# Pacing of the scatter DMAs that move token rows to their expert slots, on the GpSimd queue

A Trainium2 kernel in raw Bass, reviewed for correctness before it was run.

## The reference

~~~python
import numpy as np
import jax
import jax.numpy as jnp
def _softmax(x, axis=-1):
    return jax.nn.softmax(x, axis=axis)
def _gelu(x):
    return jax.nn.gelu(x, approximate=True)
def _silu(x):
    return jax.nn.silu(x)
def _sigmoid(x):
    return jax.nn.sigmoid(x)
def _layernorm(x, axis=-1, eps=1e-05):
    m = jnp.mean(x, axis=axis, keepdims=True)
    v = jnp.var(x, axis=axis, keepdims=True)
    return (x - m) / jnp.sqrt(v + eps)
def _scatter_add(tgt, idx, src, axis=0):
    return tgt.at[idx].add(src)
def _segment_sum(src, seg, n):
    return jax.ops.segment_sum(src, seg, n)
kernel_name = 'mk_prb_d1_jaxref_r8_0222c1'
def setup_inputs(seed: int=0):
    np.random.seed(seed)
    _w = jnp.asarray
    def _L0_attn_setup():
        import jax, jax.numpy as jnp
        import numpy as np
        D_MODEL = 256
        N_HEADS = 16
        HEAD_DIM = D_MODEL // N_HEADS
        NEG_BIG = -1e+30
        key = jax.random.key(seed)
        ks = jax.random.split(key, 9)
        B, T = (2, 256)
        s_in = 1.0 / np.sqrt(D_MODEL)
        s_hd = 1.0 / np.sqrt(D_MODEL)
        return {'q_input': jax.random.normal(ks[0], (B, T, D_MODEL), dtype=jnp.float32), 'Wq': jax.random.normal(ks[1], (D_MODEL, D_MODEL), dtype=jnp.float32) * s_in, 'bq': jnp.zeros((D_MODEL,), dtype=jnp.float32), 'Wk': jax.random.normal(ks[2], (HEAD_DIM, D_MODEL), dtype=jnp.float32) * s_in, 'bk': jnp.zeros((HEAD_DIM,), dtype=jnp.float32), 'Wv': jax.random.normal(ks[3], (HEAD_DIM, D_MODEL), dtype=jnp.float32) * s_in, 'bv': jnp.zeros((HEAD_DIM,), dtype=jnp.float32), 'Wo': jax.random.normal(ks[4], (D_MODEL, D_MODEL), dtype=jnp.float32) * s_hd, 'bo': jnp.zeros((D_MODEL,), dtype=jnp.float32)}
    _L0_attn_in = _L0_attn_setup()
    def _L0_ffn_setup():
        import jax, jax.numpy as jnp
        import numpy as np
        H = 256
        M = 176
        E = 32
        TOPK = 6
        G = 8
        TOPK_G = 4
        SH = 2
        B, S = (1, 128)
        key = jax.random.key(seed)
        ks = jax.random.split(key, 9)
        sc = 0.02
        return {'x': jax.random.normal(ks[0], (B, S, H), dtype=jnp.float32), 'w_router': jax.random.normal(ks[1], (H, E), dtype=jnp.float32) * sc, 'corr_bias': jax.random.normal(ks[2], (E,), dtype=jnp.float32) * 0.1, 'gate_w': jax.random.normal(ks[3], (E, H, M), dtype=jnp.float32) * sc, 'up_w': jax.random.normal(ks[4], (E, H, M), dtype=jnp.float32) * sc, 'down_w': jax.random.normal(ks[5], (E, M, H), dtype=jnp.float32) * sc, 'sh_gate_w': jax.random.normal(ks[6], (H, M * SH), dtype=jnp.float32) * sc, 'sh_up_w': jax.random.normal(ks[7], (H, M * SH), dtype=jnp.float32) * sc, 'sh_down_w': jax.random.normal(ks[8], (M * SH, H), dtype=jnp.float32) * sc}
    _L0_ffn_in = _L0_ffn_setup()
    _d = {'L0_attn_q_input': _L0_attn_in['q_input'], 'L0_attn_Wq': _L0_attn_in['Wq'], 'L0_attn_bq': _L0_attn_in['bq'], 'L0_attn_Wk': _L0_attn_in['Wk'], 'L0_attn_bk': _L0_attn_in['bk'], 'L0_attn_Wv': _L0_attn_in['Wv'], 'L0_attn_bv': _L0_attn_in['bv'], 'L0_attn_Wo': _L0_attn_in['Wo'], 'L0_attn_bo': _L0_attn_in['bo'], 'L0_ffn_w_router': _L0_ffn_in['w_router'], 'L0_ffn_corr_bias': _L0_ffn_in['corr_bias'], 'L0_ffn_gate_w': _L0_ffn_in['gate_w'], 'L0_ffn_up_w': _L0_ffn_in['up_w'], 'L0_ffn_down_w': _L0_ffn_in['down_w'], 'L0_ffn_sh_gate_w': _L0_ffn_in['sh_gate_w'], 'L0_ffn_sh_up_w': _L0_ffn_in['sh_up_w'], 'L0_ffn_sh_down_w': _L0_ffn_in['sh_down_w']}
    _x0 = _d['L0_attn_q_input']
    _d['L0_attn_q_input'] = jax.random.normal(jax.random.fold_in(jax.random.key(seed), 1), (4, 512, 256), dtype=_x0.dtype)
    del _x0
    return _d
def reference(L0_attn_q_input, L0_attn_Wq, L0_attn_bq, L0_attn_Wk, L0_attn_bk, L0_attn_Wv, L0_attn_bv, L0_attn_Wo, L0_attn_bo, L0_ffn_w_router, L0_ffn_corr_bias, L0_ffn_gate_w, L0_ffn_up_w, L0_ffn_down_w, L0_ffn_sh_gate_w, L0_ffn_sh_up_w, L0_ffn_sh_down_w):
    def _L0_attn_ref(q_input, Wq, bq, Wk, bk, Wv, bv, Wo, bo):
        import jax, jax.numpy as jnp
        import numpy as np
        D_MODEL = 256
        N_HEADS = 16
        HEAD_DIM = D_MODEL // N_HEADS
        NEG_BIG = -1e+30
        B, T, _ = q_input.shape
        scale = 1.0 / np.sqrt(HEAD_DIM)
        q = (q_input @ Wq.T + bq).reshape(B, T, N_HEADS, HEAD_DIM).transpose(0, 2, 1, 3)
        k = q_input @ Wk.T + bk
        v = q_input @ Wv.T + bv
        pos = jnp.arange(T)
        mask = pos[None, :] < pos[:, None]
        scores = jnp.einsum('bhtd,bsd->bhts', q, k) * scale
        scores = jnp.where(mask[None, None, :, :], scores, NEG_BIG)
        attn = jax.nn.softmax(scores, axis=-1)
        row_valid = jnp.any(mask, axis=-1)
        attn = attn * row_valid[None, None, :, None].astype(attn.dtype)
        out = jnp.einsum('bhts,bsd->bhtd', attn, v)
        out = out.transpose(0, 2, 1, 3).reshape(B, T, D_MODEL)
        out = out @ Wo.T + bo
        return out
    def _L0_ffn_ref(x, w_router, corr_bias, gate_w, up_w, down_w, sh_gate_w, sh_up_w, sh_down_w):
        import jax, jax.numpy as jnp
        import numpy as np
        H = 256
        M = 176
        E = 32
        TOPK = 6
        G = 8
        TOPK_G = 4
        SH = 2
        B, S = (1, 128)
        b, s, h = x.shape
        xf = x.reshape(-1, h)
        T = xf.shape[0]
        logits = xf @ w_router
        scores = jax.nn.sigmoid(logits)
        sfc = scores + corr_bias
        grp = sfc.reshape(T, G, E // G)
        top2, _ = jax.lax.top_k(grp, 2)
        group_scores = top2.sum(-1)
        _, gidx = jax.lax.top_k(group_scores, TOPK_G)
        group_mask = jax.nn.one_hot(gidx, G, dtype=jnp.float32).sum(axis=1) > 0
        score_mask = jnp.repeat(group_mask, E // G, axis=1)
        masked = jnp.where(score_mask, sfc, -jnp.inf)
        _, topk_idx = jax.lax.top_k(masked, TOPK)
        topk_w = jnp.take_along_axis(scores, topk_idx, axis=1)
        combine = jnp.zeros((T, E), dtype=x.dtype).at[jnp.arange(T)[:, None], topk_idx].add(topk_w)
        g = jnp.einsum('th,ehm->etm', xf, gate_w)
        u = jnp.einsum('th,ehm->etm', xf, up_w)
        eo = jnp.einsum('etm,emh->eth', jax.nn.silu(g) * u, down_w)
        routed = jnp.einsum('te,eth->th', combine, eo)
        shared = jax.nn.silu(xf @ sh_gate_w) * (xf @ sh_up_w) @ sh_down_w
        return (routed + shared).reshape(b, s, h)
    x = L0_attn_q_input
    xn = _layernorm(x, axis=-1)
    x = x + _L0_attn_ref(xn, L0_attn_Wq, L0_attn_bq, L0_attn_Wk, L0_attn_bk, L0_attn_Wv, L0_attn_bv, L0_attn_Wo, L0_attn_bo) + _L0_ffn_ref(xn, L0_ffn_w_router, L0_ffn_corr_bias, L0_ffn_gate_w, L0_ffn_up_w, L0_ffn_down_w, L0_ffn_sh_gate_w, L0_ffn_sh_up_w, L0_ffn_sh_down_w)
    return x
_drawn_inputs = setup_inputs
def setup_inputs(seed=0):
    import zlib
    import numpy as np
    out = dict(_drawn_inputs(seed))
    spreads = {'L0_attn_bq': (0.0, 0.594),
     'L0_attn_bk': (0.0, 0.8),
     'L0_attn_bv': (0.0, 0.1),
     'L0_attn_bo': (0.0, 0.1)}
    factors = {'L0_ffn_w_router': 4.273,
     'L0_ffn_corr_bias': 3.63,
     'L0_ffn_gate_w': 3.04,
     'L0_ffn_up_w': 3.011,
     'L0_ffn_down_w': 3.015,
     'L0_ffn_sh_gate_w': 2.975,
     'L0_ffn_sh_up_w': 2.924,
     'L0_ffn_sh_down_w': 2.929}
    for name, (base, spread) in spreads.items():
        noise = np.random.default_rng([zlib.crc32(name.encode()), seed]).standard_normal(out[name].shape)
        drawn = base * np.exp(spread * noise) if base else spread * noise
        out[name] = jnp.asarray(drawn.astype(out[name].dtype))
    for name, factor in factors.items():
        out[name] = (out[name] * factor).astype(out[name].dtype)
    return out
~~~

## The kernel before

This version passed the check below.

Parts that the change does not touch are left out, as marked.

~~~python
from contextlib import ExitStack
import numpy as np
import concourse.bass as bass
from concourse import mybir
F32 = mybir.dt.float32
BF16 = mybir.dt.bfloat16
F16 = mybir.dt.float16
U32 = mybir.dt.uint32
I32 = mybir.dt.int32
ALU = mybir.AluOpType
ACT = mybir.ActivationFunctionType
AX = mybir.AxisListType.X
P = 128
B, T, D = 4, 512, 256
NTOK = B * T
NT = NTOK // P
IT = T // P
KC = D // P
SUB = 2
SR = P // SUB
NH, HD = 16, 16
E, M = 32, 176
MR = M - P
G, GE = 8, 4
TOPK = 6
K0 = 64
VRK = K0 + HD
LAST = 2
NPB = 3
NOB = 5
WCOL = KC * 2 * M + 2 * D
GU = KC * 2 * M
NSLOT = ((NTOK * TOPK) // SR + E - 1 + SUB - 1) // SUB
FULL = NTOK + P
RS = 4
ROUNDS = NSLOT // RS
assert NSLOT % RS == 0
TOKEN = D + E
ROW = TOKEN + 4
HUGE = 3e38
BIG = 1e30
EPS = 1e-5
SCALE = 0.25
ST_GROUP = 4
NG = NH // ST_GROUP
NPX = 4
NXN = 8
NY = 6
NST = 4
S_BANKS, O_BANK, X_BANK = (4, 5), 6, 7
HEADS_SUM = 8
QP, KP = (0, 0, 1, 1, 0, 2), (0, 1, 0, 1, 2, 0)
X_CUTS = ((0, 2), (2, 4), (4, 8), (8, 12), (12, 16))
SH = ((0, P), (P, P), (2 * P, 2 * M - 2 * P))
DIES = ((18, 21), (21, 25), (25, 27), (27, 30), (30, 31), (31, 32))
NPAD = 4
EARLY_ROUTING, EARLY_CLEARS = 10, 18
CLEARED = (NSLOT + NPAD - 1) // NPAD
COPIED = 4
ZEROED = NTOK // (NPAD * P)
INITS = COPIED + SUB * 2 + 2 * (SUB - 1) * ZEROED + IT
NIX = 3
NCP = 2
PIECES = 8
TAIL_ORDER = (0, 1, 3, 2)
ROUND = float(1 << 23)
class Once:
    def __init__(self, eng):
        self.eng, self.top = eng, {}
    def wait_ge(self, sem, value):
        if value > self.top.get(id(sem), 0):
            self.top[id(sem)] = value
            self.eng.wait_ge(sem, value)
class Chain:
    def __init__(self, sem):
        self.sem, self.n = sem, 0
    def mark(self, ins):
        ins.then_inc(self.sem, 1)
        self.n += 1
        return self.n
class Plan:
    def __init__(self):
        self.steps, self.nth, self.kinds = [], {}, {}
        self.used, self.last_of = {}, [None] * 8
        self.count = [0] * 9
        self.before = {}
    def add(self, kind, *args):
        self.kinds[kind] = self.kinds.get(kind, 0) + 1
        self.nth[(kind, *args)] = self.kinds[kind]
        self.steps.append((kind, *args))
    def bank(self, key, *banks, speaker=None):
        self.before[key] = [u for u in dict.fromkeys(self.last_of[k] for k in banks) if u]
        speaker = banks[0] if speaker is None else speaker
        self.count[speaker] += 1
        self.used[key] = (speaker, self.count[speaker])
        for k in banks:
            self.last_of[k] = self.used[key]
def merged(a, b):
    out, j = [], 0
    for i, f in enumerate(a):
        out.append(f)
        upto = len(b) * (i + 1) // len(a)
        out += b[j:upto]
        j = upto
    return out
def proj_steps(*units):
    out = []
    for i in range(len(units) + 2):
        out += [(f"proj{n + 1}", *units[i - n]) for n in range(3) if 0 <= i - n < len(units)]
    return out
def max_steps(b):
    if b == 0:
        return [("maxu", b, i, h0, nh, 2) for i, nh in enumerate((4, 2, 1, 1)) for h0 in range(0, NH, nh * 2)]
    return [("maxu", b, i, h0, nh, 1) for g in range(NG) for i, nh in enumerate((4, 2, 1, 1))
            for h0 in range(g * ST_GROUP, (g + 1) * ST_GROUP, nh)]
def gate_steps(b):
    out = []
    for c in range(len(SH)):
        out += [("gate", b, c), *([("gated", b, c - 1)] if c else []), ("up", b, c)]
    return out + [("gated", b, len(SH) - 1)]
def send_steps(t0, t1):
    out = []
    for t in range(t0, t1):
        out += [("fetch", u) for u in (range(4) if t == 0 else [t + 3]) if u < NT]
        out += [("send", t, k) for k in range(TOPK)]
    return out
def load_steps(e0, e1):
    return [("load", e) for e in range(e0, e1)]
def attend_steps(streams):
    out, late, due = [], None, []
    for b in range(B):
        place, done = 0, [0] * len(streams[b])
        def filler():
            nonlocal place
            place += 1
            for n, (p0, p1, steps) in enumerate(streams[b]):
                upto = max(0, min(len(steps), -(-len(steps) * (place - p0) // (p1 - p0))))
                out.extend(steps[done[n]:upto])
                done[n] = max(done[n], upto)
        for g in range(NG):
            for j in range(IT):
                for half in range(2 if T - j * P > 256 else 1):
                    out.append(("S", b, g, j, half))
                    if half == 0:
                        filler()
                filler()
                out.extend(due[0] if due else [])
                due = due[1:]
                if late is not None:
                    out.append(("PV", *late))
                    if late[2] == IT - 1:
                        due = [[("heads", *late[:2])], []]
                        if late[1] == NG - 1:
                            due += [[("attT", late[0], 0)], [("attT", late[0], 1)]]
                filler()
                late = (b, g, j)
            if b + 2 < B:
                out.append(("stack", b + 2, g))
        assert done == [len(s) for _, _, s in streams[b]], (b, done)
    return out + [("PV", *late)]
def slots_of(j):
    return range(RS * j, RS * (j + 1))
def round_of(j):
    a, b = 2 * j, 2 * j + 1
    gated = [("turn_gated", a), ("turn_gated", b)]
    if j == 0:
        return [("turn", 2), ("turn", 3)] + gated
    if j == ROUNDS - 1:
        return [("gate_up", a), ("down", j - 1), ("gate_up", b)] + gated + [("down", j)]
    return [("gate_up", a), ("gate_up", b), ("down", j - 1), ("turn", a + 2), ("turn", b + 2)] + gated
def make_plan():
    steps = [("stats", 0), ("stats", 1), ("norm", 0), ("rows_act", 0), ("stats", 2), ("norm", 1), ("rows_act", 1),
             ("stats", 3)]
    first = [(0, KC), (0, 0), (0, 1)]
    steps += [("proj1", *u) for u in first] + [("norm", 2), ("norm", 3), ("rows", 2), ("rows", 3), ("stats", 4), ("stats", 5)]
    steps += [("proj2", *u) for u in first] + [("gate", 0, 0), ("up", 0, 0), ("norm", 4), ("rows", 4), ("stats", 6)]
    steps += [("proj3", *u) for u in first] + [("stack", 0, 0), ("gate", 0, 1), ("up", 0, 1), ("norm", 5), ("rows", 5)]
    steps += [("stats", 7), ("norm", 6), ("rows", 6), ("norm", 7), ("rows", 7), ("gated", 0, 0), ("gated", 0, 1), ("masks",)]
    steps += [("gate", 0, 2), ("up", 0, 2), ("values", 0), ("gated", 0, 2)]
    steps += proj_steps((1, KC), (1, 0), (1, 1)) + [("values", 1), ("stack", 1, 0)]
    clears = [("clear", n) for n in range(CLEARED)]
    routing = [*[("groups", n) for n in range(3)], ("group_max",), *[("gtop", n) for n in range(4)], ("rmask",),
               *[("mtop", n) for n in range(4)], ("combine",), ("totals",), ("ranks",), ("offsets",), ("slot_experts",),
               *[("places", n) for n in range(6)]]
    steps += gate_steps(1)[:7]
    early = proj_steps((2, KC), (3, KC)) + [("values", 2), ("values", 3), ("sigmoid",)]
    later = gate_steps(1)[7:] + proj_steps((2, 0), (2, 1)) + gate_steps(2) + proj_steps((3, 0), (3, 1))
    others = early + merged(later, routing[:EARLY_ROUTING])
    steps += merged(merged(max_steps(0), others), clears[:EARLY_CLEARS])
    last = gate_steps(3)
    steps += [("clamp", 0)] + last[:2] + [last[3], ("mrows", 0), last[2], ("max_out", 0)] + last[4:] + [("warm",)]
    sends = send_steps(0, NT)
    third = len(sends) * 2 // 5
    streams = [
        [(0, 36, max_steps(1) + [("clamp", 1)]), (37, 38, [("mrows", 1)]), (39, 40, [("max_out", 1)]), (1, 42, routing[EARLY_ROUTING:]),
         (2, 36, merged(merged(clears[EARLY_CLEARS:], [("copy", n) for n in range(COPIED)]),
                        [("zero", n) for n in range(2 * ZEROED)]))],
        [(0, 36, max_steps(2) + [("clamp", 2)]), (37, 38, [("mrows", 2)]), (39, 40, [("max_out", 2)]), (14, 46, [("down", 0, i) for i in range(IT)]),
         (3, 48, sends[:third]), (8, 48, load_steps(0, DIES[0][0]))],
        [(0, 36, max_steps(3) + [("clamp", 3)]), (37, 38, [("mrows", 3)]), (39, 40, [("max_out", 3)]), (14, 40, [("down", 1, i) for i in range(IT)]),
         (0, 48, sends[third:2 * third]), (43, 44, load_steps(*DIES[0]))],
        [(14, 26, [("down", 2, i) for i in range(IT)]), (0, 28, sends[2 * third:]), (1, 2, load_steps(*DIES[1])),
         (14, 15, load_steps(*DIES[2])), (27, 28, load_steps(*DIES[3])), (35, 36, load_steps(*DIES[4])),
         (16, 17, [("spread",)]), (20, 21, [("experts",)]), (38, 39, [("first_rows",)]), (46, 47, load_steps(*DIES[5]))],
    ]
    steps += attend_steps(streams)
    steps += [("sa", 0), ("heads", B - 1, NG - 1), ("sa", 1), *[("sb", i) for i in range(RS)],
              ("attT", B - 1, 0), ("attT", B - 1, 1)]
    plan = Plan()
    scores = maxes = singles = firsts = 0
    for kind, *a in steps:
        plan.add(kind, *a)
        if kind == "norm":
            for t in (2 * a[0], 2 * a[0] + 1):
                plan.bank(("norm", t), t % (4 if t < 8 else 2))
        elif kind in ("proj1", "values", "gate", "up"):
            plan.bank(("proj" if kind == "proj1" else kind, *a), 4 + firsts % 4)
            firsts += 1
        elif kind == "maxu" and a[0] == 0:
            plan.bank(("maxu", *a), 2 * (maxes % 2), 2 * (maxes % 2) + 1)
            maxes += 1
        elif kind == "sa":
            plan.bank((kind, *a), a[0] % 2)
        elif kind == "sb":
            plan.bank((kind, *a), (2, 3, 0, 1)[a[0]])
        elif kind in ("maxu", "down", "attT", "totals", "ranks", "experts"):
            plan.bank((kind, *a), S_BANKS[singles % 2])
            singles += 1
# ... lines 229 to 250 left out
def build(nc, x, first, proj, tables, shared, sdn, wts, out):
    plan = make_plan()
    nth, used, before = plan.nth, plan.used, plan.before
    with ExitStack() as ctx:
        def sb(name, shape, dt=F32):
            return ctx.enter_context(nc.sbuf_tensor(name, shape, dt))
        def sbv(name, shape, dt=F32):
            return sb(name, shape, dt)[tuple(slice(None) for _ in shape)]
        def sem(name):
            return ctx.enter_context(nc.semaphore(name))
# ... lines 261 to 296 left out
        posu = sbv("posu", [P, NT, 8], U32)
        stage = sbv("stage", [P, NST, ROW])
        v_sb = sbv("v_sb", [P, NT, 2 * HD])
        mx = sbv("mx", [P, 2, NH, IT])
# ... lines 301 to 397 left out
        bank = ctx.enter_context(nc.psum_tensor("bank", [P, 8, 512], F32))
        rows_d = nc.dram_tensor("rows_d", [NTOK, ROW], F32).ap()
        q_d = nc.dram_tensor("q_d", [B, 3, D, T], BF16).ap()
        k_d = nc.dram_tensor("k_d", [B, 3, HD, T], BF16).ap()
        xg_d = nc.dram_tensor("xg_d", [CLEARED * NPAD * P, ROW], F32).ap()
        acc_d = [nc.dram_tensor(f"acc_d{i}", [SUB * FULL, D], F32).ap() for i in range(2)]
# ... lines 404 to 412 left out
        part_in = sems("part_in", 2 * PIECES)
        fetched, sent = sems("fetched", NST), sems("sent", NST)
        second_gu_done, second_dn_done, second_rest_done, first_done, weight_done, scaled_done = [
            sem(n) for n in ("second_gu_done", "second_dn_done", "second_rest_done", "first_done", "weight_done", "scaled_done")]
# ... lines 417 to 469 left out
        def sync_program(eng):
# ... lines 471 to 504 left out
            def fetch(t):
                if t == 0:
                    w.wait_ge(comb_out, 16)
                    for i in range(4):
                        w.wait_ge(row_out[i], 32)
                w.wait_ge(sent[t % NST], 16 * TOPK * (t // NST))
                eng.dma_start(stage[:, t % NST, :], rows_d[t * P:(t + 1) * P, :]).then_inc(fetched[t % NST], 16)
            def load(n):
                if n == 0:
# ... lines 514 to 534 left out
            def load_rows(j):
                if j == 0:
                    for n in range(NST):
                        w.wait_ge(sent[n], 16 * TOPK * NT // NST)
                elif j == 1:
                    w.wait_ge(pv_done, B * NG * IT)
# ... lines 541 to 797 left out
        def vector_program(eng):
# ... lines 799 to 935 left out
            def places(n):
                k6 = slice(0, TOPK)
                if 1 <= n < 5:
                    w.wait_ge(places_ready, 1)
# ... lines 940 to 997 left out
            def second_down(i):
                if i == 2:
                    k, n = used["attT", B - 1, 1]
                    w.wait_ge(filled[k], n)
                if i >= RS:
                    downs_done(w, i // RS - 1)
                eng.tensor_copy(second_dn[i % RS], weights[:, bass.ds(second[i] * WCOL + GU, D)]).then_inc(second_dn_done, 1)
            def second_down_rest(i):
                if i == 0:
                    w.wait_ge(max_in[1], 96)
                    k, n = used["S", B - 1, NG - 1, IT - 1, 0]
                    w.wait_ge(filled[k], n)
                if i >= RS:
                    downs_done(w, i // RS - 1)
                rows = slice(i % 2 * SR, i % 2 * SR + MR)
                eng.tensor_copy(second_rest[i % RS], weights[rows, bass.ds(second[i] * WCOL + GU + D, D)]
                                ).then_inc(second_rest_done, 1)
            for kind, *a in plan.steps:
                if kind == "stats":
                    statistics(*a)
                elif kind == "norm":
                    normalize(*a)
                elif kind == "proj2" and sub_by[tuple(a)] == "dve":
                    split_rest(*a)
                elif kind == "proj3" and sub_by[tuple(a)] == "dve":
                    split_low(*a)
                elif kind == "values":
                    values(*a)
                elif kind == "maxu":
                    maximum(*a)
                elif kind == "clamp":
                    clamp(*a)
                elif kind == "mrows":
                    max_parts(*a)
                elif kind == "heads":
                    heads(*a)
                elif kind == "group_max":
                    w.wait_ge(pairs_ready, 6)
                    own.mark(eng.tensor_reduce(gsum[:, :, 0:G], pairs.rearrange("p k t g -> p t g k"), AX, ALU.max))
                elif kind == "gtop":
                    w.wait_ge(dve_step, own.n)
                    top(gsum, gsel, gtop_done, *a)
                elif kind == "mtop":
                    w.wait_ge(masked_ready, 1)
                    top(masked, picked, mtop_done, *a)
                elif kind == "totals":
                    counts()
                elif kind == "ranks":
                    ranks()
                elif kind == "offsets":
                    w.wait_ge(below_ready, 1)
                    eng.tensor_reduce(offs, cmp_a, AX, ALU.add).then_inc(below_done, 1)
                elif kind == "slot_experts":
                    slot_experts()
                elif kind == "places":
                    places(*a)
                elif kind == "spread":
                    spread_experts()
                elif kind == "experts":
                    expert_numbers()
                elif kind == "masks":
                    constants_ready()
                    token_numbers()
                elif kind == "gated":
                    gated(*a)
                elif kind == "down":
                    with_bias(*a)
                elif kind == "sa" and a[0] < 2:
                    second_gate_up(*a)
                elif kind == "sb":
                    second_gate_up(a[0] + 2)
                    slot_gated(*a)
            for j in range(ROUNDS):
                early = j == ROUNDS - 1
                for i in slots_of(j)[0:2] if early else slots_of(j) if j else ():
                    if i + 2 < NSLOT:
                        second_gate_up(i + 2)
                    slot_gated(i)
                round_weights(j)
                for i in slots_of(j):
                    second_down(i)
                for i in slots_of(j):
                    second_down_rest(i)
                for i in slots_of(j)[2:4] if early else ():
                    slot_gated(i)
            def add_parts(a, h):
                w.wait_ge(part_in[a * PIECES + h // (a + 1) * (a + 1)], 16 * SUB)
                return eng.tensor_tensor(part_of(a, 0)[:, piece(h)], part_of(a, 0)[:, piece(h)], part_of(a, 1)[:, piece(h)], ALU.add)
            for h in range(PIECES):
                own.mark(add_parts(1, h))
                if TAIL_ORDER[h // 2] == B - 1:
                    k, n = used["tail", h % 2]
                    w.wait_ge(filled[k], n)
                    w.wait_ge(dve_step, own.n)
                    own.mark(eng.tensor_tensor(part_of(1, 0)[:, piece(h)], part_of(1, 0)[:, piece(h)], bank[:, k, :], ALU.add))
            for h in range(PIECES):
                own.mark(add_parts(0, h))
                w.wait_ge(dve_step, own.n)
                eng.tensor_tensor(part_of(0, 0)[:, piece(h)], part_of(0, 0)[:, piece(h)], part_of(1, 0)[:, piece(h)],
                                  ALU.add).then_inc(merged_done, 1)
        def gpsimd_program(eng):
            w, own = Once(eng), Chain(pool_step)
            eng.memset(half_neg, -0.5).then_inc(pool_ready, 1)
            for v, value in ((v_sb, 1.0), (sfc, HUGE), (masked, HUGE), (gsum, HUGE), (comb_flat, 0.0)):
                eng.memset(v, value).then_inc(pool_ready, 1)
            def deviations(g):
                ts = slice(2 * g, 2 * g + 2)
                w.wait_ge(stats_done, g + 1)
                own.mark(eng.tensor_scalar(rstd[:, ts], mv[:, ts, 1], EPS, None, ALU.add))
                w.wait_ge(pool_ready, 1)
                w.wait_ge(pool_step, own.n)
                eng.tensor_tensor(rstd[:, ts], rstd[:, ts], half_neg[:, ts], ALU.pow).then_inc(rstd_done, 1)
            def split_rest(b, c):
                i, u = qk_nth[b, c] % NPB, qk_nth[b, c]
                w.wait_ge(high_done, u + 1)
                eng.tensor_tensor(q32[:, i, :], q32[:, i, :], parts_sb[:, i, 0, :],
                                  ALU.subtract).then_inc(rest_done["pool"], 1)
            def split_low(b, c):
                i, u = qk_nth[b, c] % NPB, qk_nth[b, c]
                w.wait_ge(mid_done, u + 1)
                eng.tensor_tensor(parts_sb[:, i, 2, :], q32[:, i, :], parts_sb[:, i, 1, :],
                                  ALU.subtract).then_inc(low_done["pool"], 1)
            def group_pairs(n):
                if n == 0:
                    w.wait_ge(sigmoid_done, 1)
                    w.wait_ge(proj_in, 16)
                    w.wait_ge(pool_ready, 6)
                    own.mark(eng.tensor_tensor(sfc[:, :, 0:E], scores, cb_sb.unsqueeze(1).to_broadcast([P, NT, E]), ALU.add))
                    w.wait_ge(pool_step, own.n)
                for i, (a, c) in enumerate((((0, 1), (0, 2)), ((0, 3), (1, 2)), ((1, 3), (2, 3)))[n]):
                    eng.tensor_tensor(pairs[:, 2 * n + i], grp[:, :, :, a], grp[:, :, :, c], ALU.add).then_inc(pairs_ready, 1)
            def group_mask():
                w.wait_ge(gtop_done, 4)
                own.mark(eng.tensor_scalar(gsel[:, :, 0:G], gsel[:, :, 0:G], HUGE, None, ALU.is_ge))
                w.wait_ge(pool_step, own.n)
                own.mark(eng.tensor_scalar(gsel[:, :, 0:G], gsel[:, :, 0:G], -1.0, BIG, ALU.add, ALU.mult))
                w.wait_ge(pool_step, own.n)
                eng.tensor_tensor(masked[:, :, 0:E].rearrange("p t (g k) -> p t g k", k=GE), grp,
                                  gsel[:, :, 0:G].unsqueeze(3).to_broadcast([P, NT, G, GE]), ALU.add).then_inc(masked_ready, 1)
            def combine():
                w.wait_ge(mtop_done, 4)
                own.mark(eng.tensor_scalar(sel, picked[:, :, 0:E], HUGE, None, ALU.is_ge))
                w.wait_ge(pool_step, own.n)
                eng.tensor_copy(selb, sel).then_inc(selb_ready, 1)
                eng.tensor_tensor(comb[:, :, 0:E], sel, scores, ALU.mult).then_inc(comb_ready, 1)
            def offsets():
                w.wait_ge(ntile_done, 1)
                eng.tensor_tensor(cmp_a, ltri_sb, ntile.unsqueeze(1).to_broadcast([P, E, E]), ALU.mult).then_inc(below_ready, 1)
                w.wait_ge(below_done, 1)
                eng.tensor_tensor(ends, offs, ntile, ALU.add).then_inc(ends_ready, 1)
                eng.tensor_scalar(offs, offs, float(SR), 1.0, ALU.mult, ALU.add).then_inc(offs_ready, 1)
            def places():
                k, n = used["ranks",]
                w.wait_ge(emptied[k], n)
                w.wait_ge(offs_ready, 1)
                own.mark(eng.tensor_tensor(pos, pos, offs.unsqueeze(1).to_broadcast([P, NT, E]), ALU.add))
                w.wait_ge(pool_step, own.n)
                eng.tensor_tensor(pos, pos, sel, ALU.mult).then_inc(places_ready, 1)
            pace = 0
            def send(t, k):
                if t == 0 and k == 0:
                    w.wait_ge(cleared, 16 * CLEARED)
                    w.wait_ge(places_done, 1)
                w.wait_ge(fetched[t % NST], 16 * (t // NST + 1))
                w.wait_ge(pv_done, pace)
                eng.indirect_dma_start(
                    out=xg_d[:, :], out_offset=bass.IndirectOffsetOnAxis(ap=posu[:, t, k:k + 1], axis=0),
                    in_=stage[:, t % NST, :], in_offset=None).then_inc(sent[t % NST], 16)
            for kind, *a in plan.steps:
                if kind == "stats":
                    if a[0] == 1:
                        deviations(0)
                        w.wait_ge(proj_in, 16)
                        eng.tensor_scalar(bq_sb, bq_sb, SCALE, None, ALU.mult).then_inc(bias_ready, 1)
                    if a[0]:
                        deviations(*a)
                elif kind == "proj2" and sub_by[tuple(a)] == "pool":
                    split_rest(*a)
                elif kind == "proj3" and sub_by[tuple(a)] == "pool":
                    split_low(*a)
                elif kind == "groups":
                    group_pairs(*a)
                elif kind == "rmask":
                    group_mask()
                elif kind == "combine":
                    combine()
                elif kind == "offsets":
                    offsets()
                elif kind == "places" and a[0] == 0:
                    places()
                elif kind == "send":
                    send(*a)
                elif kind == "PV":
                    pace = nth[kind, *a]
            def add(i):
                a, y = acc_of(i), i % NY
                if i < 2:
                    w.wait_ge(init_in, 16 * INITS)
                if i == 0:
                    for t in range((B - 1) * IT):
                        w.wait_ge(stored[t % NOB], 16 * (t // NOB + 1))
                j = slot_before(i)
                if j is not None:
                    w.wait_ge(added[j % NY], 16 * (j // NY + 1))
                w.wait_ge(scaled_done, i + 1)
                eng.indirect_dma_start(
                    out=acc_d[a][:, :], out_offset=bass.IndirectOffsetOnAxis(ap=index[:, i // RS % NIX, i % RS:i % RS + 1], axis=0),
                    in_=ys[y], in_offset=None, compute_op=ALU.add).then_inc(added[y], 16)
            for i in range(NSLOT):
                add(i)
        def tensor_program(eng):
            w = Once(eng)
            def turn_tokens(g):
                w.wait_ge(first_in, 16)
                for t in (2 * g, 2 * g + 1):
                    k, n = used["norm", t]
                    for k2, n2 in before["norm", t]:
                        w.wait_ge(emptied[k2], n2)
                    w.wait_ge(norm_done, t + 1)
                    for c in range(KC):
                        ins = eng.transpose(bank[:, k, c * P:(c + 1) * P], xn[:, t % NXN, c * P:(c + 1) * P], id_sb)
                    ins.then_inc(filled[k], 1)
            def project(b, c):
                k, n = used["proj", b, c]
                rows, r0 = (P, 0) if c < KC else (HD, K0)
                for k2, n2 in before["proj", b, c]:
                    w.wait_ge(emptied[k2], n2)
                w.wait_ge(proj_in, 16)
                for t in range(b * IT, b * IT + IT):
                    k2, n2 = used["norm", t]
                    w.wait_ge(emptied[k2], n2)
                for i in range(KC):
                    wt = wq_sb[:, i, c * P:(c + 1) * P] if c < KC else wvrk_sb[:, i, :]
                    ins = eng.matmul(bank[0:r0 + rows, k, :], wt, xnT[:, i, b * T:(b + 1) * T],
                                     start=(i == 0), stop=(i == KC - 1))
                ins.then_inc(filled[k], 1)
            def turn_values(b):
                k, n = used["values", b]
                for k2, n2 in before["values", b]:
                    w.wait_ge(emptied[k2], n2)
                k2, n2 = used["proj", b, KC]
                w.wait_ge(emptied[k2], n2)
                for i in range(IT):
                    ins = eng.transpose(bank[:, k, i * (HD + E):(i + 1) * (HD + E)],
                                        vr_sb[0:HD + E, b % 2, i * P:(i + 1) * P], id_sb[0:HD + E, 0:HD + E])
                ins.then_inc(filled[k], 1)
            def scores_by_row(b, i, h0, nh, pair):
                key = ("maxu", b, i, h0, nh, pair)
                k, n = used[key]
                wide = (i + 1) * P
                w.wait_ge(stacked[b][0], 16 * 12)
                if b >= 2 and h0 >= ST_GROUP:
                    w.wait_ge(stacked[b][h0 // ST_GROUP], 16 * 6)
                w.wait_ge(mask_ready, 1)
                for k2, n2 in before[key]:
                    w.wait_ge(emptied[k2], n2)
                for p in range(pair):
                    for h in range(nh):
                        eng.matmul(bank[:, k + p, h * wide:(h + 1) * wide],
                                   qs[b % 2][0:96, h0 + p * nh + h, i * P:(i + 1) * P], ks[b % 3][0:96, 0:wide],
                                   start=True, stop=True, skip_group_check=True)
                        ins = eng.matmul(bank[:, k + p, (h + 1) * wide - P:(h + 1) * wide], mask_sb[:, 0, :],
                                         mask_sb[:, 1, :], start=False, stop=True, skip_group_check=True)
                ins.then_inc(filled[k], 1)
            def turn_max(b):
                k, n = used["mrows", b]
                for k2, n2 in before["mrows", b]:
                    w.wait_ge(emptied[k2], n2)
                w.wait_ge(clamp_done, b + 1)
                eng.transpose(bank[0:NH * IT, k, 0:P], mx[:, b % 2].rearrange("p h i -> p (h i)"),
                              id_sb).then_inc(filled[k], 1)
            def scores_by_key(b, g, j, half):
                k, n = used["S", b, g, j, half]
                heads, per = heads_of(j, half)
                c0, wide = j * P, T - j * P
                w.wait_ge(dve_ready, 3)
                w.wait_ge(max_in[b % 2], 48 * (b // 2 + 1))
                for k2, n2 in before["S", b, g, j, half]:
                    w.wait_ge(emptied[k2], n2)
                for p in range(2):
                    for m in range(per):
                        h = g * ST_GROUP + heads[p * per + m]
                        eng.matmul(bank[:, k + p, m * wide:(m + 1) * wide], ks[b % 3][0:99, c0:c0 + P],
                                   qs[b % 2][0:99, h, c0:T], start=True, stop=True, skip_group_check=True)
                        ins = eng.matmul(bank[:, k + p, m * wide:m * wide + P], mask_sb[:, 0, :], mask_sb[:, 2, :],
                                         start=False, stop=True, skip_group_check=True)
                ins.then_inc(filled[k], 1)
            def weigh_values(b, g, j):
                c0, wide = j * P, T - j * P
                w.wait_ge(values_done, b + 1)
                if j == 0:
                    for k2, n2 in before["O", b, g]:
                        w.wait_ge(emptied[k2], n2)
                for h in range(ST_GROUP):
                    half = h // 2 if wide > 256 else 0
                    heads, per = heads_of(j, half)
                    k2, n2 = used["S", b, g, j, half]
                    at = heads.index(h)
                    w.wait_ge(emptied[k2], n2)
                    ins = eng.matmul(bank[32 * h:32 * h + 32, O_BANK, c0:T], v_sb[:, b * IT + j, :],
                                     pexp_of(b, px_of[b, g, j, half])[:, at // per, at % per * wide:(at % per + 1) * wide],
                                     start=(j == 0), stop=True, skip_group_check=True)
                ins.then_inc(pv_done, 1)
            def turn_heads(b, g):
                k, n = used["heads", b, g]
                k2, n2 = used["O", b, g]
                for k3, n3 in before["heads", b, g]:
                    w.wait_ge(emptied[k3], n3)
                w.wait_ge(emptied[k2], n2)
                for i in range(IT):
                    ins = eng.transpose(bank[:, k, i * P:(i + 1) * P], o_sb[b][:, g % 2, i * P:(i + 1) * P], id_sb)
                ins.then_inc(filled[k], 1)
            def turn_attention(b, half):
                k, n = used["attT", b, half]
                for k2, n2 in before["attT", b, half]:
                    w.wait_ge(emptied[k2], n2)
                k2, n2 = used["heads", b, NG - 1]
                w.wait_ge(emptied[k2], n2)
                for i in range(2 * half, 2 * half + 2):
                    for c in range(KC):
                        ins = eng.transpose(bank[:, k, ((i % 2) * KC + c) * P:((i % 2) * KC + c + 1) * P],
                                            att[b][:, i, c * P:(c + 1) * P], id_sb)
                ins.then_inc(filled[k], 1)
            def totals():
                k, n = used["totals",]
                for k2, n2 in before["totals",]:
                    w.wait_ge(emptied[k2], n2)
                w.wait_ge(selb_ready, 1)
                eng.matmul(bank[:, k, :], mask_sb[:, 4, :], selb2, start=True, stop=True).then_inc(filled[k], 1)
            def ranks():
                k, n = used["ranks",]
# ... lines 1329 to 1529 left out
def kernel(**inputs):
# ... lines 1531 to 1542 left out
    arrays = dict(
        x=a["q_input"].reshape(NTOK, D),
        first=side_by_side(c["ident"], c["col"]),
        proj=side_by_side(chunked(a["Wq"].reshape(NH, HD, D).transpose(1, 0, 2).reshape(D, D).T, KC),
# ... lines 1547 to 1549 left out
                          np.tile(a["bk"], P // HD), rows(a["bv"]), rows(a["corr_bias"])),
# ... lines 1551 to 1556 left out
    args = [nc.dram_tensor(k, v.shape, mybir.dt.from_np(v.dtype), kind="ExternalInput").ap()
            for k, v in arrays.items()]
    y = nc.dram_tensor("out_y", (NTOK, D), F32, kind="ExternalOutput").ap()
# ... lines 1560 to 1563 left out
~~~

## The change

The change bounds how many indirect row scatters are outstanding at once. Before it issues scatter number `TOPK * t + k`, GpSimd waits until the one `IN_FLIGHT = 3` places earlier has completed, using that tile's existing `sent` semaphore. This keeps the DMA rings from filling with scattered rows, so the expert loads and attention transfers that share the engines get through sooner. Data, indices and destinations stay as they were.

~~~diff
--- before.py
+++ after.py
@@ -59,8 +59,9 @@
 COPIED = 4
 ZEROED = NTOK // (NPAD * P)
 INITS = COPIED + SUB * 2 + 2 * (SUB - 1) * ZEROED + IT
 NIX = 3
+IN_FLIGHT = 3
 NCP = 2
 PIECES = 8
 TAIL_ORDER = (0, 1, 3, 2)
 ROUND = float(1 << 23)
@@ -1159,8 +1160,11 @@
                     w.wait_ge(cleared, 16 * CLEARED)
                     w.wait_ge(places_done, 1)
                 w.wait_ge(fetched[t % NST], 16 * (t // NST + 1))
                 w.wait_ge(pv_done, pace)
+                n = TOPK * t + k - IN_FLIGHT
+                if n >= 0:
+                    w.wait_ge(sent[n // TOPK % NST], 16 * (n // TOPK // NST * TOPK + n % TOPK + 1))
                 eng.indirect_dma_start(
                     out=xg_d[:, :], out_offset=bass.IndirectOffsetOnAxis(ap=posu[:, t, k:k + 1], axis=0),
                     in_=stage[:, t % NST, :], in_offset=None).then_inc(sent[t % NST], 16)
             for kind, *a in plan.steps:
~~~

## The check

The check is the build for the chip, then a run in the instruction-level simulator with its race detector on. The run must end, and the outputs must be finite and agree with the reference within bounds. The ways it can end:

A. it passes
B. a data race: two accesses to the same memory (SBUF, PSUM or DRAM) that nothing orders, a PSUM bank conflict among them
C. a semaphore race: a wait that different increments can meet, or an increment or clear that is not ordered with a wait and can change what the wait sees
D. deadlock or hang: instructions wait on each other for ever, whether the build finds the cycle, the simulator stops, or the run times out
E. NaN or inf turns up in an output or on the way
F. wrong values: finite, but they differ from the reference by more than the check allows
G. a read of memory that was never written or still holds another tile's data, or an access out of bounds
H. the build refuses the kernel: no space, an operand or instruction that the hardware rules do not allow, or a check of the builder such as low-precision accumulation
I. the chip stops the program with an error

## The review, before the run

The diff adds one constant and one wait in `send` on GpSimd. No address, shape, dtype or arithmetic changes. The risk lies in the wait's value, in whether it can always be met, and in which increments can meet it.

**Index arithmetic.** Scatter `n` belongs to tile `n // TOPK`, so its semaphore is `sent[n // TOPK % NST]`; Python reads this as `(n // 6) % 4`, which is right. Each lap of a stage slot adds 6 × 16, and scatter `n % 6` ends at `16 * (lap * 6 + n % 6 + 1)`.
- t=0, k=3: n=0, `sent[0]` ≥ 16.
- t=4, k=0: n=21, tile 3, `sent[3]` ≥ 64.
- t=5, k=2: n=29, tile 4, lap 1, `sent[0]` ≥ 192.
- t=15, k=5: n=92, tile 15, lap 3, `sent[3]` ≥ 16 × 21 = 336.

All are reachable totals.

**Deadlock.** The awaited scatter was always issued three sends earlier on the same engine, and its DMA needs nothing further from GpSimd. `fetch(t)` on sync waits for `16 * TOPK * (t // NST)`, which sends of older tiles supply. `pv_done` and `pace` are unchanged. No cycle is visible.

**`Once`.** It is keyed by semaphore and skips only values already passed. The targets on each `sent[s]` rise, so none is wrongly dropped. The local `n` shadows nothing used later in `send`.

**Data ordering.** The stage slot is still refilled only after all six scatters of its previous lap. `load_rows` still waits for `16 * TOPK * NT // NST` = 384 on each of the four semaphores. Clearing, placing and fetching still precede the scatter through `cleared`, `places_done` and `fetched`. An added wait removes no order, so no new data race, stale read or NaN follows.

**Which increments can meet the new wait.** This is the place that deserves the least trust. At t=0, k=3 the engine has issued scatters 0, 1 and 2, all with `.then_inc(sent[t % NST], 16)` on `sent[0]`. The wait then asks `sent[0]` ≥ 16. Nothing orders these three completions.

The Trainium skill's page on DMA bandwidth and descriptors says that the 16 increments of a DMA issued from GpSimd come as separate +1s from independent engines. It says that DMAs sharing a semaphore can fill each other's count, and it asks for one semaphore per in-flight slot. Six increments from scatter 0, five from scatter 1 and five from scatter 2 already make 16, with scatter 0 unfinished. A complete scatter 1 would also satisfy the wait.

The same holds at k=4, where scatters 1, 2 and 3 can be open for target 32. It recurs in every tile whenever a later scatter in flight belongs to the awaited scatter's tile. At k=0, n is the previous tile's k=3, and its k=4 and k=5 also count on that semaphore. Only at k=2, where n is the previous tile's k=5, does the target equal everything issued on its semaphore.

The earlier waits on `sent` avoided this. They ask for multiples of 96, a whole lap, when no later scatter of that slot can have been issued because its `fetch` still waits. Other DMA streams shown follow the same discipline: `added` has one semaphore per `ys` buffer, `fetched` one per stage slot, and `init_in` waits for its full total.

The premature pass would not corrupt values, because the wait only paces. A detector that checks whether a wait identifies its increments need not care about that, and should report it at the fourth send. The main way to pass is a detector that treats DMAs of one GpSimd queue as completing in order.

Chances: A 15%, B 2%, C 79%, D 2%, E 0.3%, F 0.5%, G 0.4%, H 0.5%, I 0.3%.

Forecast: C

## The result

The version failed with a semaphore race.

~~~text
SemaphoreRace: Pool (I-7922) waits for semaphore $189 sent0 >= 16, which can be met by Pool (I-7912) (incremented it to 16) and also by Pool (I-7919) (incremented it to 48): on hardware the wait may pass after either.
~~~

## Why

**The lines.** The fault is the new wait, taken together with the increment that was already there:

`w.wait_ge(sent[n // TOPK % NST], 16 * (n // TOPK // NST * TOPK + n % TOPK + 1))`

`in_=stage[:, t % NST, :], in_offset=None).then_inc(sent[t % NST], 16)`

All six scatters of a tile add to one semaphore. Except at k = 2, the new wait asks for a count in the middle of those six, as if the count named one particular scatter.

**Counting to the message.** The targets of 16 on `sent[0]` come down to one case. The factor `n // TOPK // NST * TOPK + n % TOPK + 1` is 1 only when `n // TOPK // NST` is 0 and `n % TOPK` is 0. On `sent[0]` that means n = 0, so the wait stands at t = 0, k = 3. `fetch` and `load_rows` wait on `sent` only for multiples of 96.

Before that wait Pool has issued k = 0, 1 and 2 of tile 0, each adding 16 to `sent[0]`. Nothing orders their completions. In the simulated run one of them took the semaphore to 16 and another took it to 48. Scatters after k = 2 are issued only behind the wait, so the increment to 48 must also belong to these three. The tool reports that the wait "can be met by" either. The wait was meant to say that scatter 0 is complete, and a count of 16 cannot say that.

**The pattern goes on.** The target equals everything issued on its semaphore only at k = 2, where n is k = 5 of the tile before. At k = 0 and k = 1 later scatters of the previous tile are already out on that semaphore. At k = 3, 4 and 5 two later scatters of the same tile are.

**Other lines.** `IN_FLIGHT = 3` sets the distance, and this is what leaves up to two later scatters out on the awaited semaphore; at a distance of 1 each target would be the total issued on its semaphore. The index arithmetic has no part in the fault: it picks the intended semaphore and total. The waits on `cleared`, `places_done`, `fetched` and `pv_done` are unchanged. The old waits on `sent` passed in the version before. Each asks for a full lap of six, and no scatter beyond that lap can have been issued, because its `fetch` still waits.

**Repair.** No repair is shown. The certain one is to take the new wait out, which gives back the version that passed. Two ways of keeping some pacing, both not run:
- Wait only at k = 0 with t > 0, on `sent[(t - 1) % NST]`, for `16 * TOPK * ((t - 1) // NST + 1)`. That is the total of everything issued on the semaphore so far, so only completion of all of it meets the wait. The bound becomes six scatters.
- Keep three in flight with three new semaphores: scatter n increments number n % 3 and, from n = 3 on, first waits there for 16 * (n // 3). Each then has one scatter outstanding. `fetch` and `load_rows` would have to be counted again on these semaphores.

By this counting, either would make the pacing wait unambiguous.

**Not settled.** Only one report is shown, so whether the later ambiguous waits would be reported too is not seen. The message names two of the three scatters and does not say why the middle one is left out. No timing is shown, so what the pacing gained is unknown.

## On a chip

The early pass can happen on a chip: the Trainium skill's page on DMA bandwidth and descriptors says that the count of a DMA issued from GpSimd arrives as +1s from 16 engines that finish independently, and that DMAs sharing a semaphore can fill one another's count. By the code it should not change the output, because this wait only paces, and the stage refill and the later loads still wait for full laps of 96; the limit of three scatters might simply not be kept. Nothing was run on a chip.

## The review in hindsight

The review was right, and the deciding step was to list what was outstanding at the first new wait: scatters 0, 1 and 2, all on `sent[0]`, against a target of 16. It forecast a report "at the fourth send", which is the only place where the target on `sent[0]` is 16. It then separated these targets from the older ones, which ask for whole laps of 96 and had passed. It also found k = 2 to be the one trip where the target is the full issued total. It named the main way to be wrong, a detector that takes one queue's DMAs as completing in order; the message shows that the detector does not. The index check and the deadlock check before it were sound, but neither by itself shows this fault.

## What to carry to other kernels

When a wait is added to a semaphore that several DMAs increment, list every DMA that may be outstanding on it at that point. If the target is below the total issued so far, and nothing makes the later ones wait for the earlier, the wait does not identify any one of them, even when all come from one queue. Wait for the full total of everything that can have been issued on it, or give each in-flight slot its own semaphore, as the Trainium skill's DMA page asks. This holds for a wait that only paces too: the race check refused one on which, by the code, no data depends.
